# A change to a kernel

A Trainium2 kernel in raw Bass. Each change is traced through the code before it is run; then its result is given, and at the end why.

## The inputs

From the reference program:

~~~python
kernel_name = 'mk_gnn_preln_d2_gnn_r8_997d68'
~~~

The reference program's inputs, by name, type and shape:

~~~text
x: float32 [6250, 128]
src: int32 [100000]
dst: int32 [100000]
edge_attr_128: float32 [100000, 128]
L0_gnn_W1: float32 [2, 128, 128]
L0_gnn_b1: float32 [2, 128]
L0_gnn_gamma: float32 [2, 128]
L0_gnn_beta: float32 [2, 128]
L0_gnn_W2: float32 [2, 128, 128]
L0_gnn_b2: float32 [2, 128]
L1_gnn_w1a: float32 [128, 128]
L1_gnn_b1a: float32 [128]
L1_gnn_w1b: float32 [128, 128]
L1_gnn_b1b: float32 [128]
L1_gnn_eps1: float32 []
L1_gnn_w2a: float32 [128, 128]
L1_gnn_b2a: float32 [128]
L1_gnn_w2b: float32 [128, 128]
L1_gnn_b2b: float32 [128]
L1_gnn_eps2: float32 []
~~~

## The kernel

This version passes the check below. Parts that the changes do not touch are left out, as marked.

~~~python
from contextlib import ExitStack
from itertools import accumulate, groupby
from math import sqrt
import concourse.bass as bass
from concourse import mybir
ALU = mybir.AluOpType
ACT = mybir.ActivationFunctionType
AX_X = mybir.AxisListType.X
F32 = mybir.dt.float32
I32 = mybir.dt.int32
I16 = mybir.dt.int16
F16 = mybir.dt.float16
BF16 = mybir.dt.bfloat16
P = 128
NODES = 6250
EDGES = 100000
D = 128
EPP = 4
SUP = P * EPP
SUPERS = -(-EDGES // SUP)
TAIL_START = EDGES - SUP
OVERLAP = SUPERS * SUP - EDGES
SLOTS = 4
TURNS = SUPERS // SLOTS
HALVES = (range(0, 2), range(2, SLOTS))
WINDOWS = len(HALVES)
# ... lines 27 to 29 left out
PADDED = BLOCKS * P
# ... lines 31 to 33 left out
FIRST = P
SECOND = SUPERS - FIRST
LAST_BLOCK = NODES - (BLOCKS - 1) * P
# ... lines 37 to 56 stand in the diff
UNIT_SIZES = unit_sizes()
# ... lines 58 to 63 stand in the diff
    UNIT_RUNS.append((same[0], len(same), UNIT_END[same[0]] - n, n))
KEPT_TURNS = TURNS - SKIP
LEFT_PAIRS = KEPT_TURNS // 2
UPG = 12
KEPT = (LEFT_PAIRS + 1) * UPG
RING = 3
CELL_RING = 6
EDGE_TURNS = 2 * TURNS
RAW_TURNS = 2
ROW_SLOT = 2
ROW_TURNS = (25, TURNS - 1)
# ... lines 75 to 82 stand in the diff
    c0, c1 = LAYER_CHUNKS[layer], LAYER_CHUNKS[layer + 1]
    at = [c0 + (c1 - c0) * min(max(t - RAW_TURNS, 0), COUNT_TURNS) // COUNT_TURNS for t in (k, k + 1)]
    return range(at[0], at[1])
def slot_chunks(n, u):
# ... lines 87 to 93 stand in the diff
    return sum(not by_rows(t, u) for t in range(n % 2, n + 1, 2))
def hots(n):
    return sum(len(turn_chunks(t)) > 0 for t in range(n + 1))
MOST_CHUNKS = max(len(turn_chunks(n)) for n in range(EDGE_TURNS))
SPLIT = [(0, 13), (13, 25), (25, 37), (37, BLOCKS)]
HALF_B = SPLIT[1][1]
PARTS = 3
LN_EPS = 1e-5
BN_EPS = 1e-5
LAYERS = 4
# ... lines 104 to 110 stand in the diff
def group_cols(g):
    return g * GB * P, len(group_blocks(g)) * P
def real_cols(g):
    c0, n = group_cols(g)
    return min(n, NODES - c0)
def gnn_kernel(nc, x, src, dst, edge_attr, W1, b1, gamma, beta, W2, b2,
               w1a, b1a, w1b, b1b, eps1, w2a, b2a, w2b, b2b, eps2, out):
    with ExitStack() as ctx:
        ctx.enter_context(nc.allow_non_contiguous_dma(reason="columns of biases"))
        def sb(name, shape, dt=F32):
            return ctx.enter_context(nc.sbuf_tensor(name, shape, dt))
        def sem(name):
            return ctx.enter_context(nc.semaphore(name))
        count_store = nc.dram_tensor("count_store", [KEPT, P, CB], F16, kind="Internal").ap()
        table = nc.dram_tensor("node_table", [PADDED, D], F32, kind="Internal").ap()
        ident = sb("ident", [P, P])
# ... lines 127 to 132 stand in the diff
        bias_second = sb("bias_second", [P, LAYERS])
        bn_gamma = sb("bn_gamma", [P, 2])
        bn_beta = sb("bn_beta", [P, 2])
        bias_last = sb("bias_last", [P, D])
# ... lines 137 to 139 left out
        hid = sb("hid", [P, PADDED])
        raw = hid[:, 0:4 * SUP].bitcast(I32).rearrange("p (t e) -> p t e", t=4)
# ... lines 142 to 148 stand in the diff
        raw_neg_mean = hid[:, RAW0 + 9 * RAW_CHUNKS:RAW0 + 10 * RAW_CHUNKS]
        raw_var = hid[:, RAW0 + 10 * RAW_CHUNKS:RAW0 + 11 * RAW_CHUNKS]
        raw_rstd = hid[:, RAW0 + 11 * RAW_CHUNKS:RAW0 + 12 * RAW_CHUNKS]
        chunk_stat = sb("chunk_stat", [P, 2, 2 * EPP])
        win_stat = sb("win_stat", [P, 2, 3])
        src_all = sb("src_all", [P, SUPERS + SLOTS, EPP], I32)
        loc_all = sb("loc_all", [P, SUPERS, EPP])
# ... lines 156 to 171 stand in the diff
        rows_h = sb("rows_h", [P, BLOCKS, D])
        acc = sb("acc", [P, ACC])
        hid_rows = hid[:, :].rearrange("p (b d) -> p b d", d=D)
# ... lines 175 to 192 left out
        cells = cell_room[:, 0:CELL_RING * CB].rearrange("p (r c) -> p r c", c=CB)
        counts = [cell_room[:, 0:UPG * HALF_B * CW].rearrange("p (s c) -> p s c", s=UPG),
                  hid[:, :].bitcast(F16)[:, 0:UPG * (BLOCKS - HALF_B) * CW].rearrange("p (s c) -> p s c", s=UPG)]
        row_slot = sb("row_slot", [P, EPP * D])
        product = row_slot[:, 0:UPG * CW].rearrange("p (s c) -> p s c", s=UPG)
        count_out = sb("count_out", [P, 2, CB], F16)
        xp_room = sb("xp_room", [P, BLOCKS * PARTS * D], BF16)
        xp = xp_room[:, :].rearrange("p (b q d) -> p b q d", q=PARTS, d=D)
        w_rows = xp_room[:, 0:8 * D].bitcast(F32).rearrange("p (k d) -> p k d", d=D)
        src_hot = xp_room[:, 8 * D:(8 + 2 * MOST_CHUNKS) * D].bitcast(F16).rearrange("p (h j d) -> p h j d", h=2, d=D)
        LN0 = (8 + 2 * MOST_CHUNKS) * D
        ln_stats = xp_room[:, LN0:LN0 + 12 * BLOCKS].bitcast(F32).rearrange("p (b k) -> p b k", k=6)
        RING0 = LN0 + 5 * D
        ea = xp_room[:, RING0:RING0 + 2 * RING * SLOTS * EPP * D].bitcast(F32).rearrange(
            "p (t u j d) -> p t u j d", t=RING, u=SLOTS, j=EPP)
        psG = ctx.enter_context(nc.psum_tensor("psG", [P, 4, 512], F32))
        psA = ctx.enter_context(nc.psum_tensor("psA", [P, 4, 512], F32))
        iota_bank = psG[:, 2, :].bitcast(I16)
# ... lines 211 to 228 left out
        unit_step = sem("unit_step")
        shift_ready = sem("shift_ready")
        flag_turned = sem("flag_turned")
        shift_turned = sem("shift_turned")
        flag_ready = sem("flag_ready")
        chunks_turned = sem("chunks_turned")
        cell_shift_ready = sem("cell_shift_ready")
        cell_shift_turned = sem("cell_shift_turned")
# ... lines 237 to 242 stand in the diff
        centred = sem("centred")
# ... lines 244 to 281 left out
        windows_opened = sem("windows_opened")
        windows_cleared = sem("windows_cleared")
        edges_added = sem("edges_added")
        src_hot_ready = sem("src_hot_ready")
        cells_ready = sem("cells_ready")
        cells_used = sem("cells_used")
        count_evicted = sem("count_evicted")
        count_stored = [sem(f"count_stored{h}") for h in range(2)]
# ... lines 290 to 301 left out
        LAG = 2
        NSPLIT = len(SPLIT)
        CHUNK_ROWS = ((0, FIRST), (1, COUNTED - FIRST))
        STAT_COLS = ((0, 0, 0, 3, 2, 0), (1, 0, 3, 1, 0, 256), (2, 1, 0, 1, 1, 256), (3, 1, 1, 3, 3, 0))
        CHUNK_COLS = (((0, 0), (3, 400)), ((2, 0), (3, 432)))
# ... lines 307 to 309 left out
        def load_plan(eng):
            eng.wait_ge(plan_ready, 2)
# ... lines 312 to 326 left out
        def _(sp):
            def load_indices(arr, k, loaded):
                half = FIRST * SUP
                sp.dma_start(raw[:, k, :], arr[0:half].rearrange("(s e) -> s e", e=SUP)).then_inc(loaded, 16)
                sp.dma_start(raw[0:SECOND - 1, k + 1, :],
                             arr[half:half + (SECOND - 1) * SUP].rearrange("(s e) -> s e", e=SUP)).then_inc(loaded, 16)
                sp.dma_start(raw[SECOND - 1:SECOND, k + 1, :],
                             arr[TAIL_START:EDGES].rearrange("(s e) -> s e", s=1)).then_inc(loaded, 16)
            load_indices(src, 0, src_loaded)
            sp.wait_ge(pad_cleared, 1)
            for g in range(GROUPS):
# ... lines 338 to 341 left out
                else:
                    sp.dma_start(rows_x[0:LAST_BLOCK, b0, :], x[b0 * P:NODES, :]).then_inc(x_loaded[g], 16)
            load_indices(dst, 2, dst_loaded)
            for l in range(2):
                sp.dma_start(w_first[:, l, :], W1[l]).then_inc(params_loaded, 16)
                sp.dma_start(w_second[:, l, :], W2[l]).then_inc(params_loaded, 16)
# ... lines 348 to 369 left out
            def gather_rows(layer, t):
                for k, (first, used) in enumerate(zip(ROW_STARTS, ROW_TURNS)):
                    p0 = (t - first) * ROW_STEP
                    if not 0 <= p0 < P:
                        continue
                    if t == first:
                        sp.wait_ge(table_written, 16 * GROUPS * (layer + 1))
                        if layer or k:
                            last = (layer * TURNS + ROW_TURNS[k - 1] - (0 if k else TURNS)) * SLOTS + ROW_SLOT
                            sp.wait_ge(summed, last + 1)
# ... lines 380 to 387 left out
            def store_table(version):
                for g in range(GROUPS):
                    b0, nb = g * GB, len(group_blocks(g))
                    sp.wait_ge(rows_ready, version * LG + g + 1)
                    sp.dma_start(table_b[:, b0:b0 + nb, :], rows_h[:, b0:b0 + nb, :]).then_inc(table_written, 16)
            def edges(layer):
                for n in range(layer * TURNS, (layer + 1) * TURNS):
                    for k in units_in(turn_chunks(n)):
                        sp.wait_ge(count_evicted, k + 1)
                        sp.dma_start(count_store[k], count_out[:, k % 2, :]).then_inc(count_stored[k % 2], 16)
                    if n + RING < EDGE_TURNS:
                        sp.wait_ge(scattered[n % 2], sp.snap(rounds * (n // 2 + 1) + 1))
                        load_turn(n + RING)
                    gather_rows(layer, n % TURNS)
            def load_half(layer, k, h):
# ... lines 403 to 405 left out
                sp.wait_ge(counts_used[h], n)
# ... lines 407 to 409 left out
            def load_counts(layer):
                sp.wait_ge(parts_ready, (layer - 1) * NSPLIT)
# ... lines 412 to 419 left out
            rounds = load_rounds(sp)
            edges(0)
# ... lines 422 to 428 stand in the diff
            load_half(2, 0, 0)
# ... lines 430 to 434 left out
            for g in range(GROUPS):
                b0, nb = g * GB, len(group_blocks(g))
                sp.wait_ge(rows_ready, LAYERS * LG + g + 1)
# ... lines 438 to 440 left out
                else:
                    sp.dma_start(out[b0 * P:NODES, :], rows_h[0:LAST_BLOCK, b0, :]).then_inc(out_written, 16)
            sp.wait_ge(out_written, 16 * GROUPS)
        @block.gpsimd
        def _(pool):
# ... lines 446 to 448 left out
            nc.gpsimd.memset(ident[:, :], 0.0).then_inc(consts_made, 1)
            pool.wait_ge(consts_made, 3)
            nc.gpsimd.affine_select(out=ident[:, :], in_=ident[:, :], compare_op=ALU.not_equal, fill=1.0,
                                    base=0, pattern=[[-1, P]], channel_multiplier=1).then_inc(consts_made, 1)
            nc.gpsimd.iota(iota_c[:, :], pattern=[[1, IOTA]], base=0, channel_multiplier=0).then_inc(more_consts, 1)
# ... lines 454 to 459 stand in the diff
                    pool.wait_ge(table_written, 16 * GROUPS * 2)
                for n in range(layer * TURNS, (layer + 1) * TURNS):
                    if n == RAW_TURNS:
# ... lines 463 to 495 left out
        def _(act):
# ... lines 497 to 511 left out
            def centre_raw(n):
                act.wait_ge(raw_var_ready, n + 1)
                act.activation(raw_rstd, raw_var, ACT.Sqrt, bias=small_eps[:, 0:1]).then_inc(raw_std_ready, 1)
                for u in range(SLOTS):
                    for j in range(EPP):
                        c = u * EPP + j
                        last = act.activation(xg[:, n, u, j, :], xg[:, n, u, j, :], ACT.Relu, bias=raw_neg_mean[:, c:c + 1])
# ... lines 519 to 525 stand in the diff
                             ).then_inc(count_evicted, 1)
# ... lines 527 to 591 left out
            def hidden(layer, g):
                c0, w = group_cols(g)
                act.wait_ge(first_done, layer * LG + g + 1)
                bank = g % 4 if layer != 2 else g % 2
                act.activation(hid[:, c0:c0 + w], psG[:, bank, 0:w], ACT.Identity if layer < 2 else ACT.Relu,
                               bias=bias_first[:, layer:layer + 1]).then_inc(hid_ready, 1)
            def second_out(layer, g):
                c0, w = group_cols(g)
# ... lines 600 to 602 left out
            def rows_out(layer, g):
# ... lines 604 to 607 left out
                bank = g % 4 if layer != 2 else 2 + g % 2
                act.copy(rows_h[:, b0:b0 + nb, :], psG[:, bank, 0:nb * P].rearrange("p (b d) -> p b d", d=D)
                         ).then_inc(rows_ready, 1)
            def mlp(layer):
# ... lines 612 to 619 left out
                for g in range(GROUPS + behind):
                    if g < GROUPS and layer < 2:
                        c0, w = group_cols(g)
# ... lines 623 to 630 left out
            for g in range(GROUPS):
                c0, w = group_cols(g)
# ... lines 633 to 655 left out
        def _(dve):
            steps = [0]
            def link(ins):
                steps[0] += 1
                ins.then_inc(vec, 1)
                dve.wait_ge(vec, steps[0])
# ... lines 662 to 670 left out
            def norm_rows(q):
# ... lines 672 to 689 left out
                for g in range(GROUPS + LAG):
# ... lines 691 to 697 left out
                    if q == 1 and g >= LAG:
                        c0, w = group_cols(g - LAG)
# ... lines 700 to 702 left out
            def raw_statistics(n):
# ... lines 704 to 717 left out
                nc.vector.scalar_tensor_tensor(out=raw_var, in0=raw_tmp[:, 2, :], scalar=1.0 / D,
                                               in1=raw_var, op0=ALU.mult, op1=ALU.add).then_inc(raw_var_ready, 1)
# ... lines 720 to 750 left out
            def add_windows(layer, q, uses, adds):
# ... lines 752 to 754 left out
                for h, first in enumerate(firsts):
                    dve.wait_ge(window_added, dve.snap(adds + h + 1))
                    window_add(psG[:, q, h * WIN:(h + 1) * WIN], first, WIN).then_inc(window_added, 1)
# ... lines 758 to 761 left out
            def set_windows(n, r, rows, iota):
                q, super0 = n % 2, (n % TURNS) * SLOTS
                pair0 = super0 // 2
                nc.vector.tensor_scalar(first_i[:, q, :], pair_f[:, pair0:pair0 + WINDOWS],
                                        round_off[0:1, bass.DynSlice(r, 1)], float(NODES),
                                        ALU.add, ALU.min).then_inc(firsts_set[q], 1)
                loc = loc_all[:, super0:super0 + SLOTS, :].rearrange("p s j -> p (s j)")
                nc.vector.scalar_tensor_tensor(
# ... lines 770 to 773 left out
                    op0=ALU.subtract, op1=ALU.is_equal).then_inc(hot_set[q], 1)
            def chunk_rows(n):
                chunks = turn_chunks(n)
                if not chunks:
# ... lines 778 to 786 stand in the diff
                    src_lo_all[:, chunks[0]:chunks[-1] + 1].unsqueeze(2).broadcast_to((P, len(chunks), P)),
# ... lines 788 to 797 stand in the diff
                rows = xg[:, n % 2, u, :, :].rearrange("p j d -> p (j d)")
                if by_rows(n, u):
                    k, rows = ROW_TURNS.index(n % TURNS), row_slot[:, :]
                    dve.wait_ge(row_landed[k], 16 * SUP * (n // TURNS + 1))
                else:
# ... lines 803 to 815 stand in the diff
                            chunk_cells(c)
                        if n > RAW_TURNS:
# ... lines 818 to 820 left out
                            windows_of(layer, n, r, hot[:, n % 2, :, :, :])
# ... lines 822 to 827 stand in the diff
                with dve.Fori(0, rounds) as r:
# ... lines 829 to 834 left out
            def add_late_windows(q, uses, adds, firsts):
                dve.wait_ge(reduced[q], dve.snap(uses + 1))
                for h, first in enumerate(firsts):
                    dve.wait_ge(added, dve.snap(adds + (h + 1)))
                    window_add(psG[:, q, h * WIN:(h + 1) * WIN], first, WIN).then_inc(added, 1)
            def late_windows(layer, k, q):
# ... lines 841 to 844 left out
                with dve.Fori(0, rounds) as r:
                    uses = dve.snap(m + r)
                    add_late_windows(q, uses, dve.snap(r * WINDOWS + a), late_columns(q, uses))
                    nc.vector.tensor_scalar(first_i[:, q, :], pair_f[:, bass.DynSlice(pair0, WINDOWS)],
                                            round_off[0:1, bass.DynSlice(r, 1)], float(NODES),
                                            ALU.add, ALU.min).then_inc(firsts_ready[q], 1)
                    loc = loc_all[:, bass.DynSlice(super0, SLOTS), :].rearrange("p s j -> p (s j)")
                    nc.vector.scalar_tensor_tensor(
# ... lines 853 to 855 left out
                        op0=ALU.subtract, op1=ALU.is_equal).then_inc(hot_ready[q], 1)
            def add_units(layer, k, adds):
# ... lines 858 to 861 left out
                for w, first in enumerate(firsts):
                    dve.wait_ge(added, dve.snap(adds + (w + 1)))
                    window_add(product[:, w, :], first, CW).then_inc(added, 1)
            def counted_edges(layer):
# ... lines 866 to 876 left out
                end = dve.snap(pairs * pair_adds(rounds) + rounds * WINDOWS + before)
# ... lines 878 to 895 left out
            def mlp(layer):
                if layer < 2:
                    for g in range(GROUPS):
                        c0, _ = group_cols(g)
# ... lines 900 to 907 left out
                    nc.vector.tensor_tensor(bn_scale[:, :], bn_tmp[:, :], bn_gamma[:, layer:layer + 1], ALU.mult).then_inc(bn_step, 1)
                    dve.wait_ge(bn_step, 4 * layer + 3)
                    nc.vector.tensor_tensor(bn_tmp[:, :], bn_mv[:, 0:1], bn_scale[:, :], ALU.mult).then_inc(bn_step, 1)
                    dve.wait_ge(bn_step, 4 * layer + 4)
                    nc.vector.tensor_tensor(bn_shift[:, :], bn_beta[:, layer:layer + 1], bn_tmp[:, :], ALU.subtract).then_inc(bn_ready, 1)
# ... lines 913 to 933 left out
                else:
                    if layer == 2:
                        nc.vector.tensor_tensor(rows_x[:, :, :], rows_x[:, :, :],
                                                bias_last[:, :].unsqueeze(1).broadcast_to((P, BLOCKS, D)),
                                                ALU.add).then_inc(bias_added, 1)
                    behind = LAG + 1
                    for g in range(GROUPS + (behind if layer == 2 else 0)):
                        if g < GROUPS:
                            c0, w = group_cols(g)
                            dve.wait_ge(second_done, layer * LG + g + 1)
                            nc.vector.tensor_scalar(acc[:, c0:c0 + w], psA[:, g % 4, 0:w],
                                                    bias_second[:, layer:layer + 1], 0.0,
                                                    ALU.add, ALU.max).then_inc(next_ready, 1)
                        if layer == 2 and g >= behind:
                            c0, w = group_cols(g - behind)
                            dve.wait_ge(rows_turned, layer * LG + g - behind + 1)
                            nc.vector.tensor_scalar(acc[:, c0:c0 + w], acc[:, c0:c0 + w], one_eps[:, 1:2], None,
                                                    ALU.mult).then_inc(acc_scaled, 1)
# ... lines 952 to 958 left out
            for h, rows in halves:
# ... lines 960 to 971 stand in the diff
            for h, rows in halves:
# ... lines 973 to 982 left out
            link(nc.vector.tensor_tensor(pair_last_f[:, :], pair(last_f, 0, PAIRED), pair(last_f, 1, PAIRED), ALU.max))
            for k in range(2):
                nc.vector.tensor_tensor(pair(shift_f, k, PAIRED), pair(base_f, k, PAIRED), pair_f[:, :],
# ... lines 986 to 1028 stand in the diff
                nc.vector.tensor_copy(src_c[:, h * FIRST:h * FIRST + rows, :].rearrange("p s j -> p j s"),
                                      psG[:, bank, at:at + EPP * rows].rearrange("p (j s) -> p j s", j=EPP)).then_inc(src_cells, 1)
            dve.wait_ge(src_cells, 2)
            nc.vector.tensor_scalar(src_hi, src_c, P.bit_length() - 1, None, ALU.arith_shift_right).then_inc(src_cells, 1)
# ... lines 1033 to 1035 left out
            for h, rows in CHUNK_ROWS:
                bank, at = CHUNK_COLS[1][h]
                part = slice(h * FIRST, h * FIRST + rows)
                nc.vector.scalar_tensor_tensor(
# ... lines 1040 to 1042 left out
                    op0=ALU.mult, op1=ALU.add).then_inc(src_cells, 1)
            dve.wait_ge(src_cells, 6)
            dve.wait_ge(cell_shift_turned, 2)
            for bank in range(2):
                part = slice(bank * 512, min(CHUNKS, (bank + 1) * 512))
# ... lines 1048 to 1053 stand in the diff
            link(nc.vector.memset(loc_all[0:OVERLAP // EPP, SUPERS - 1, :], -1.0))
            dve.wait_ge(params_loaded, PARAMS)
            for k in range(2):
                link(nc.vector.tensor_scalar(one_eps[:, k:k + 1], eps_col[:, k:k + 1], 1.0, None, ALU.add))
            rounds = load_rounds(dve)
            for q in range(2):
# ... lines 1060 to 1066 stand in the diff
                    dve.wait_ge(consts_made, 4)
                elif layer == 1:
# ... lines 1069 to 1081 left out
        def _(pe):
# ... lines 1083 to 1097 left out
            def turn_rows(q):
                for g in range(GROUPS):
# ... lines 1100 to 1102 left out
                    for k, b in enumerate(group_blocks(g)):
                        last = nc.tensor.transpose(psG[:, g % 4, k * P:(k + 1) * P], rows_h[:, b, :], ident[:, :])
                    last.then_inc(cols_turned, 1)
# ... lines 1106 to 1124 stand in the diff
                with pe.Fori(0, rounds) as r:
                    pe.wait_ge(hot_set[q], pe.snap(rounds * (n // 2) + r + (spare_sets(layer, q) + 1)))
# ... lines 1127 to 1132 left out
                                    psG[:, q, h * WIN:(h + 1) * WIN], ea[:, t, u, j, :], rows[:, u, j, :],
                                    start=(u == slots[0] and j == 0), stop=(u == slots[-1] and j == EPP - 1))
# ... lines 1135 to 1140 stand in the diff
                out_cols = psA[:, 0, 0:UPG * CW].rearrange("p (s c) -> p s c", s=UPG)
                g = pe.snap(k + groups_before(layer, pairs) + 1)
# ... lines 1143 to 1175 left out
            def mlp(layer):
                if layer < 2:
                    pe.wait_ge(window_added, pe.snap(rounds * ((layer + 1) * TURNS * WINDOWS) + ((layer + 1) * 2 * WINDOWS + 1)))
                    pe.wait_ge(count_evicted, LAYER_UNITS[layer])
# ... lines 1180 to 1203 left out
            def first_product(layer, g, bank, banks):
                c0, w = group_cols(g)
# ... lines 1206 to 1209 left out
            def second_product(layer, g):
                c0, w = group_cols(g)
# ... lines 1212 to 1245 left out
            for h, rows in CHUNK_ROWS:
                for k, m, j, nj, bank, at in STAT_COLS:
                    for i in range(nj):
                        c0 = at + i * COUNTED + h * FIRST
                        col = m * EPP + j + i
# ... lines 1251 to 1257 stand in the diff
                             ).then_inc(shift_turned, 1)
            pe.wait_ge(loc_ready, 2)
            for k in range(2):
                for h, rows in CHUNK_ROWS:
                    bank, at = CHUNK_COLS[k][h]
                    for j in range(EPP):
                        last = nc.tensor.transpose(psG[:, bank, at + j * rows:at + (j + 1) * rows],
                                                   flt[0:rows, 2 * k + h, j * P:(j + 1) * P], ident[0:rows, 0:rows])
                last.then_inc(chunks_turned, 1)
# ... lines 1267 to 1276 stand in the diff
                if layer < 2:
# ... lines 1278 to 1303 left out
~~~

## The check

Each version is built for the chip and then run in the instruction-level simulator with its race detector on. The run must end, and the outputs must be finite and agree with the reference within bounds. A version can fail by a data race, a semaphore race, a deadlock, NaN or inf, wrong values, a read of memory that it has not written, or a refusal by the build. The simulator fills memory that was never written with NaN and refuses most reads of bytes that still belong to an earlier tile.

## Change 1, to the kernel above

~~~diff
--- before.py
+++ after.py
@@ -37,20 +37,25 @@
 SKIP = 34
 COUNTED = SKIP * SLOTS
 CHUNKS = COUNTED * EPP
-CW = 40
+CW = 38
+HALF = P // 2
+HALVES_OF = 2 * CHUNKS
 CB = BLOCKS * CW
 CBANKS = -(-CB // 512)
-IOTA = CB // 2
+IOTA = (CB // 2 + 3) // 4 * 4
+CELL_PARTS = ((0, IOTA), (IOTA, CB))
 def unit_sizes():
     sizes, c = [], 0
-    while c < CHUNKS:
+    while c < HALVES_OF:
         n = 1
-        while n < 16 and c + n < CHUNKS:
-            a, b = c * P / EDGES, (c + n + 1) * P / EDGES
+        while n < 32 and c + n < HALVES_OF:
+            a, b = c * HALF / EDGES, (c + n + 1) * HALF / EDGES
             degree = EDGES / (NODES * (a + b))
-            if NODES * (b * b - a * a) + 1 + 0.9 * sqrt((n + 1) * P) / degree > CW - 1:
+            if NODES * (b * b - a * a) + 1 + sqrt((n + 1) * HALF) / degree > CW - 1:
                 break
             n += 1
+        if c < CHUNKS <= c + n:
+            n -= (c + n) % 2
         sizes.append(n)
         c += n
     return sizes
@@ -58,6 +63,9 @@
 UNITS = len(UNIT_SIZES)
 UNIT_END = list(accumulate(UNIT_SIZES))
 UNIT_OF = [k for k, n in enumerate(UNIT_SIZES) for _ in range(n)]
+PIECES = [[(0, P)] if UNIT_OF[2 * c] == UNIT_OF[2 * c + 1] else [(0, HALF), (HALF, P)] for c in range(CHUNKS)]
+USED_AFTER = list(accumulate(map(len, PIECES)))
+UNIT_USED = [USED_AFTER[(e - 1) // 2] - e % 2 for e in UNIT_END]
 UNIT_RUNS = []
 for n, same in groupby(range(UNITS), key=lambda k: UNIT_SIZES[k]):
     same = list(same)
@@ -75,8 +83,8 @@
 ROW_STARTS = (2, 26)
 ROW_STEP = 6
 RAW_CHUNKS = SLOTS * EPP
-LAYER_UNITS = [min(range(UNITS), key=lambda k: abs(2 * UNIT_END[k] - CHUNKS)) + 1, UNITS]
-LAYER_CHUNKS = [0] + [UNIT_END[k - 1] for k in LAYER_UNITS]
+LAYER_UNITS = [min((k for k in range(UNITS) if UNIT_END[k] % 2 == 0), key=lambda k: abs(UNIT_END[k] - CHUNKS)) + 1, UNITS]
+LAYER_CHUNKS = [0] + [UNIT_END[k - 1] // 2 for k in LAYER_UNITS]
 COUNT_TURNS = TURNS - 1 - RAW_TURNS
 def turn_chunks(n):
     layer, k = divmod(n, TURNS)
@@ -87,7 +95,7 @@
     chunks = turn_chunks(n)
     return [c for i, c in enumerate(chunks) if 1 + i * (SLOTS - 1) // len(chunks) == u]
 def units_in(chunks):
-    return [UNIT_OF[c] for c in chunks if c + 1 in UNIT_END]
+    return [UNIT_OF[e] for c in chunks for e in (2 * c, 2 * c + 1) if e + 1 in UNIT_END]
 def by_rows(n, u):
     return u == ROW_SLOT and n % TURNS in ROW_TURNS
 def landed(n, u):
@@ -104,7 +112,7 @@
 assert TURNS % 2 == 1 and 2 * SLOTS * EPP * WIN <= CELL_RING * CB
 assert SUPERS % SLOTS == 0 and OVERLAP % EPP == 0 and SECOND <= P
 assert FIRST <= COUNTED < SUPERS and UNITS == KEPT and KEPT_TURNS % 2 == 1 and SKIP % 2 == 0
-assert CB % 2 == 0 and IOTA <= 1024 and MOST_CHUNKS <= CELL_RING and EPP * D == 512
+assert CB % 2 == 0 and CB - IOTA <= IOTA <= 1024 and MOST_CHUNKS <= CELL_RING and EPP * D == 512
 assert CBANKS == 4 and UPG * CW <= 512 and HALF_B * UPG >= CELL_RING * BLOCKS // 2
 def group_blocks(g):
     return range(g * GB, min((g + 1) * GB, BLOCKS))
@@ -127,6 +135,7 @@
         iota_c = sb("iota_c", [P, IOTA], I16)
         round_off = sb("round_off", [P, BLOCKS + 1])
         ones_row = sb("ones_row", [1, P])
+        half_rows = sb("half_rows", [1, 2, P])
         w_first = sb("w_first", [P, LAYERS, D])
         w_second = sb("w_second", [P, LAYERS, D])
         bias_first = sb("bias_first", [P, LAYERS])
@@ -142,7 +151,7 @@
         flt = hid[:, 4 * SUP:8 * SUP].rearrange("p (t e) -> p t e", t=4)
         src_c = hid[:, 8 * SUP:8 * SUP + CHUNKS].bitcast(I32).rearrange("p (s j) -> p s j", j=EPP)
         src_hi = hid[:, 8 * SUP + CHUNKS:8 * SUP + 2 * CHUNKS].bitcast(I32).rearrange("p (s j) -> p s j", j=EPP)
-        cell_shift_f = hid[0:1, 8 * SUP + 2 * CHUNKS:8 * SUP + 3 * CHUNKS]
+        edge_cell = hid[:, 8 * SUP:8 * SUP + CHUNKS]
         RAW0 = 8 * SUP + 3 * CHUNKS + SUPERS
         raw_stats = hid[:, RAW0:RAW0 + 6 * RAW_CHUNKS].rearrange("p (c k) -> p c k", k=6)
         raw_tmp = hid[:, RAW0 + 6 * RAW_CHUNKS:RAW0 + 9 * RAW_CHUNKS].rearrange("p (k c) -> p k c", k=3)
@@ -156,16 +165,18 @@
         base_f = hid[0:1, 8 * SUP + 3 * CHUNKS:8 * SUP + 3 * CHUNKS + SUPERS]
         pair_f = sb("pair_f", [1, PAIRED])
         spare = hid[0:1, 0:4 * SUP]
-        unit_f = spare[:, 0:3 * KEPT].rearrange("o (k s) -> o k s", k=3)
+        unit_f = spare[:, 0:KEPT]
         unit_i = sb("unit_i", [1, KEPT], I32)
         shift_f = spare[:, SUP:SUP + SUPERS]
         last_f = spare[:, SUP + SUPERS:SUP + 2 * SUPERS]
         pair_last_f = spare[:, 0:PAIRED]
         reached_f = spare[:, PAIRED:PAIRED + BLOCKS]
-        chunk_f = spare[:, SUP + 2 * SUPERS:SUP + 2 * SUPERS + 2 * CHUNKS].rearrange("o (m c) -> o m c", m=2)
+        chunk_f = spare[:, SUP + 2 * SUPERS:SUP + 2 * SUPERS + HALVES_OF]
+        cell_shift_f = chunk_f
         plan_f = sb("plan_f", [1, 4])
         plan_i = sb("plan_i", [1, 4], I32)
         use_counts = sb("use_counts", [P, 1])
+        fit_max = sb("fit_max", [P, 1])
         cell_all = sb("cell_all", [P, CHUNKS])
         src_lo_all = sb("src_lo_all", [P, CHUNKS])
         rows_x = sb("rows_x", [P, BLOCKS, D])
@@ -237,6 +248,8 @@
         rounds_ready = sem("rounds_ready")
         more_consts = sem("more_consts")
         plan_ready = sem("plan_ready")
+        fit_step = sem("fit_step")
+        fit_turned = sem("fit_turned")
         vec = sem("vec")
         ln_var_ready = sem("ln_var_ready")
         ln_std_ready = sem("ln_std_ready")
@@ -422,7 +435,7 @@
             store_table(1)
             edges(1)
             skipped, pairs, use = load_plan(sp)
-            sp.wait_ge(cells_used, CHUNKS)
+            sp.wait_ge(cells_used, USED_AFTER[-1])
             sp.wait_ge(hot_set[1], sp.snap(rounds * TURNS + 1))
             for h in range(2):
                 sp.wait_ge(count_stored[h], 16 * len(range(h, UNITS, 2)))
@@ -454,6 +467,10 @@
             nc.gpsimd.iota(round_off[:, :], pattern=[[WIN, BLOCKS + 1]], base=0, channel_multiplier=0,
                            allow_small_or_imprecise_dtypes=True).then_inc(more_consts, 1)
             nc.gpsimd.memset(ones_row[:, :], 1.0).then_inc(more_consts, 1)
+            nc.gpsimd.memset(half_rows[:, 0, 0:HALF], 1.0).then_inc(more_consts, 1)
+            nc.gpsimd.memset(half_rows[:, 0, HALF:P], 0.0).then_inc(more_consts, 1)
+            nc.gpsimd.memset(half_rows[:, 1, 0:HALF], 0.0).then_inc(more_consts, 1)
+            nc.gpsimd.memset(half_rows[:, 1, HALF:P], 1.0).then_inc(more_consts, 1)
             pool.wait_ge(src_ready, 2)
             for layer in range(2):
                 if layer == 1:
@@ -519,7 +536,7 @@
                     last.then_inc(raw_centred, 1)
             def units_out(chunks):
                 for k in units_in(chunks):
-                    act.wait_ge(cells_used, UNIT_END[k])
+                    act.wait_ge(cells_used, UNIT_USED[k])
                     if k >= 2:
                         act.wait_ge(count_stored[k % 2], 16 * (k // 2))
                     act.copy(count_out[:, k % 2, :], psA[:, :, :].rearrange("p k c -> p (k c)")[:, 0:CB]
@@ -778,9 +795,9 @@
                     return
                 slot = hots(n) % 2
                 if n >= 2 and turn_chunks(n - 2):
-                    dve.wait_ge(cells_used, turn_chunks(n - 2)[-1] + 1)
+                    dve.wait_ge(cells_used, USED_AFTER[turn_chunks(n - 2)[-1]])
                 elif hots(n) > 2:
-                    dve.wait_ge(cells_used, [c for t in range(n - RAW_TURNS) for c in turn_chunks(t)][-1] + 1)
+                    dve.wait_ge(cells_used, USED_AFTER[[c for t in range(n - RAW_TURNS) for c in turn_chunks(t)][-1]])
                 nc.vector.tensor_tensor(
                     src_hot[:, slot, 0:len(chunks), :],
                     iota_bank[:, 0:P].unsqueeze(1).broadcast_to((P, len(chunks), P)),
@@ -788,10 +805,10 @@
                     ALU.is_equal).then_inc(src_hot_ready, 1)
             def chunk_cells(c):
                 if c >= CELL_RING:
-                    dve.wait_ge(cells_used, c - CELL_RING + 1)
-                for h in range(2):
-                    nc.vector.tensor_scalar(cells[:, c % CELL_RING, h * IOTA:(h + 1) * IOTA], iota_bank[:, 0:IOTA],
-                                            float(h * IOTA), cell_all[:, c:c + 1], ALU.add, ALU.is_equal
+                    dve.wait_ge(cells_used, USED_AFTER[c - CELL_RING])
+                for c0, c1 in CELL_PARTS:
+                    nc.vector.tensor_scalar(cells[:, c % CELL_RING, c0:c1], iota_bank[:, 0:c1 - c0],
+                                            float(c0), cell_all[:, c:c + 1], ALU.add, ALU.is_equal
                                             ).then_inc(cells_ready, 1)
             def slot_sum(n, u):
                 dve.wait_ge(ea_staged, (n - RAW_TURNS) * SLOTS + u + 1)
@@ -803,13 +820,23 @@
                     dve.wait_ge(gathered[n % 2][u], 16 * EPP * landed(n, u))
                 nc.vector.tensor_tensor(ea[:, n % RING, u, :, :].rearrange("p j d -> p (j d)"), ea_stage, rows,
                                         ALU.add).then_inc(summed, 1)
+            def choose_plan():
+                dve.wait_ge(fit_turned, 1)
+                nc.vector.tensor_reduce(plan_f[:, 2:3], psA[0:1, 3, 0:P], AX_X, ALU.max).then_inc(fit_step, 1)
+                dve.wait_ge(fit_step, 3)
+                nc.vector.tensor_scalar(plan_f[:, 3:4], plan_f[:, 2:3], float(CW), None, ALU.is_lt).then_inc(flag_ready, 1)
+                dve.wait_ge(flag_ready, 1)
+                nc.vector.tensor_copy(plan_i[:, 3:4], plan_f[:, 3:4])
+                nc.vector.tensor_scalar(plan_i[:, 1:2], plan_f[:, 3:4], float(SKIP), None, ALU.mult).then_inc(plan_ready, 1)
+                nc.vector.tensor_scalar(plan_i[:, 2:3], plan_f[:, 3:4], -float(SKIP // 2), float(TURNS // 2), ALU.mult,
+                                        ALU.add).then_inc(plan_ready, 1)
             def edges(layer):
                 clear_windows(layer)
                 final = (layer + 1) * TURNS - 1
                 for n in range(layer * TURNS, final + 1):
                     chunk_rows(n)
                     if n == final:
-                        dve.wait_ge(cells_used, LAYER_CHUNKS[layer + 1])
+                        dve.wait_ge(cells_used, USED_AFTER[LAYER_CHUNKS[layer + 1] - 1])
                         windows_of(layer, n, dve.snap(rounds * 0), last_hot)
                     for u in range(SLOTS):
                         for c in slot_chunks(n, u):
@@ -822,6 +849,10 @@
                     if n == 0:
                         for u in range(SLOTS):
                             slot_sum(RAW_TURNS, u)
+                        choose_plan()
+                    elif n == 1:
+                        dve.wait_ge(flag_turned, 1)
+                        nc.vector.tensor_copy(use_counts[:, :], psA[:, 2, 0:1]).then_inc(flag_ready, 1)
                 q = 1 - final % 2
                 add_windows(layer, q, dve.snap(rounds * ((final + 2 - q) // 2)),
                             dve.snap(rounds * (final * WINDOWS) + (2 * layer + 1) * WINDOWS))
@@ -960,12 +991,11 @@
                 f = flt[0:rows, 2 + h, :]
                 st = win_stat[0:rows, h, :]
                 chunk = chunk_stat[0:rows, h, :]
-                by_chunk = f.rearrange("p (j e) -> p j e", j=EPP)
+                by_half = f.rearrange("p (j e) -> p j e", e=HALF)
                 link(nc.vector.tensor_copy(f, raw[0:rows, 2 + h, :]))
-                nc.vector.tensor_reduce(chunk[:, 0:EPP], by_chunk, AX_X, ALU.min)
-                link(nc.vector.tensor_reduce(chunk[:, EPP:2 * EPP], by_chunk, AX_X, ALU.max))
-                nc.vector.tensor_reduce(st[:, 0:1], chunk[:, 0:EPP], AX_X, ALU.min)
-                link(nc.vector.tensor_reduce(st[:, 1:2], chunk[:, EPP:2 * EPP], AX_X, ALU.max))
+                nc.vector.tensor_reduce(st[:, 1:2], f, AX_X, ALU.max)
+                link(nc.vector.tensor_reduce(chunk, by_half, AX_X, ALU.min))
+                link(nc.vector.tensor_reduce(st[:, 0:1], chunk, AX_X, ALU.min))
                 nc.vector.tensor_tensor(st[:, 2:3], st[:, 1:2], st[:, 0:1], ALU.subtract).then_inc(stat_ready, 1)
                 nc.vector.tensor_scalar(f, f, st[:, 0:1], None, ALU.subtract).then_inc(loc_float, 1)
             raw_statistics(0)
@@ -986,43 +1016,32 @@
                                         ALU.subtract).then_inc(shift_ready, 1)
             link(nc.vector.tensor_tensor(pair_last_f[:, :], pair_last_f[:, :], pair_f[:, :], ALU.subtract))
             link(nc.vector.tensor_reduce(plan_f[:, 0:1], pair_last_f[:, :], AX_X, ALU.max))
-            dve.wait_ge(more_consts, 3)
+            dve.wait_ge(more_consts, 7)
             link(nc.vector.tensor_scalar(reached_f[:, :], round_off[0:1, 0:BLOCKS], plan_f[:, 0:1], None, ALU.is_le))
             link(nc.vector.tensor_reduce(plan_f[:, 1:2], reached_f[:, :], AX_X, ALU.add))
             nc.vector.tensor_copy(plan_i[:, 0:1], plan_f[:, 1:2]).then_inc(rounds_ready, 1)
             raw_sums(0)
             raw_statistics(1)
-            by_super = chunk_f[:, :, :].rearrange("o m (s j) -> o m s j", j=EPP)
+            by_super = chunk_f.rearrange("o (s j) -> o s j", j=2 * EPP)
             for k, m, j, nj, bank, at in STAT_COLS:
-                nc.vector.tensor_copy(by_super[:, m, :, j:j + nj],
+                nc.vector.tensor_copy(by_super[:, :, m * EPP + j:m * EPP + j + nj],
                                       psA[0:1, bank, at:at + nj * COUNTED].rearrange("o (j s) -> o s j", j=nj)
                                       ).then_inc(unit_step, 1)
             dve.wait_ge(unit_step, len(STAT_COLS))
             for k0, nk, c0, m in UNIT_RUNS:
-                for k, op in ((0, ALU.min), (1, ALU.max)):
-                    nc.vector.tensor_reduce(unit_f[:, k, k0:k0 + nk],
-                                            chunk_f[:, k, c0:c0 + nk * m].rearrange("o (u c) -> o u c", c=m), AX_X, op
-                                            ).then_inc(unit_step, 1)
-            dve.wait_ge(unit_step, len(STAT_COLS) + 2 * len(UNIT_RUNS))
+                nc.vector.tensor_reduce(unit_f[:, k0:k0 + nk],
+                                        chunk_f[:, c0:c0 + nk * m].rearrange("o (u c) -> o u c", c=m), AX_X, ALU.min
+                                        ).then_inc(unit_step, 1)
+            dve.wait_ge(unit_step, len(STAT_COLS) + len(UNIT_RUNS))
             for k0, nk, c0, m in UNIT_RUNS:
                 nc.vector.tensor_copy(cell_shift_f[:, c0:c0 + nk * m].rearrange("o (u c) -> o u c", c=m),
-                                      unit_f[:, 0, k0:k0 + nk].unsqueeze(2).broadcast_to((1, nk, m))).then_inc(unit_step, 1)
-            nc.vector.tensor_copy(unit_i[:, :], unit_f[:, 0, :])
-            nc.vector.tensor_tensor(unit_f[:, 2, :], unit_f[:, 1, :], unit_f[:, 0, :], ALU.subtract).then_inc(unit_step, 1)
-            dve.wait_ge(unit_step, len(STAT_COLS) + 3 * len(UNIT_RUNS) + 1)
-            nc.vector.tensor_tensor(cell_shift_f.rearrange("o (s j) -> o s j", j=EPP),
-                                    base_f[:, 0:COUNTED].unsqueeze(2).broadcast_to((1, COUNTED, EPP)),
-                                    cell_shift_f.rearrange("o (s j) -> o s j", j=EPP), ALU.subtract).then_inc(cell_shift_ready, 1)
-            link(nc.vector.tensor_reduce(plan_f[:, 2:3], unit_f[:, 2, :], AX_X, ALU.max))
-            nc.vector.tensor_scalar(plan_f[:, 3:4], plan_f[:, 2:3], float(CW), None, ALU.is_lt).then_inc(flag_ready, 1)
-            dve.wait_ge(flag_ready, 1)
-            nc.vector.tensor_copy(plan_i[:, 3:4], plan_f[:, 3:4])
-            nc.vector.tensor_scalar(plan_i[:, 1:2], plan_f[:, 3:4], float(SKIP), None, ALU.mult).then_inc(plan_ready, 1)
-            nc.vector.tensor_scalar(plan_i[:, 2:3], plan_f[:, 3:4], -float(SKIP // 2), float(TURNS // 2), ALU.mult,
-                                    ALU.add).then_inc(plan_ready, 1)
+                                      unit_f[:, k0:k0 + nk].unsqueeze(2).broadcast_to((1, nk, m))).then_inc(unit_step, 1)
+            nc.vector.tensor_copy(unit_i[:, :], unit_f).then_inc(unit_step, 1)
+            dve.wait_ge(unit_step, len(STAT_COLS) + 2 * len(UNIT_RUNS) + 1)
+            nc.vector.tensor_tensor(cell_shift_f.rearrange("o (s j) -> o s j", j=2 * EPP),
+                                    base_f[:, 0:COUNTED].unsqueeze(2).broadcast_to((1, COUNTED, 2 * EPP)),
+                                    cell_shift_f.rearrange("o (s j) -> o s j", j=2 * EPP), ALU.subtract).then_inc(cell_shift_ready, 1)
             raw_sums(1)
-            dve.wait_ge(flag_turned, 1)
-            nc.vector.tensor_copy(use_counts[:, :], psA[:, 2, 0:1]).then_inc(flag_ready, 1)
             dve.wait_ge(chunks_turned, 2)
             for h, rows in CHUNK_ROWS:
                 bank, at = CHUNK_COLS[0][h]
@@ -1048,6 +1067,10 @@
                 nc.vector.tensor_tensor(cell_all[:, part], cell_all[:, part], psA[:, bank, 0:part.stop - part.start],
                                         ALU.add).then_inc(src_cells, 1)
             dve.wait_ge(src_cells, 8)
+            nc.vector.scalar_tensor_tensor(out=edge_cell, in0=src_hi.rearrange("p s j -> p (s j)"), scalar=-float(CW),
+                                           in1=cell_all[:, :], op0=ALU.mult, op1=ALU.add).then_inc(fit_step, 1)
+            dve.wait_ge(fit_step, 1)
+            nc.vector.tensor_reduce(fit_max[:, :], edge_cell, AX_X, ALU.max).then_inc(fit_step, 1)
             dve.wait_ge(shift_turned, 1)
             link(nc.vector.tensor_tensor(loc_all[:, :, :], loc_all[:, :, :],
                                          psG[:, 1, 0:SUPERS].unsqueeze(2).broadcast_to((P, SUPERS, EPP)), ALU.add))
@@ -1060,7 +1083,7 @@
                 dve.sem_inc(firsts_set[q], 1)
                 dve.sem_inc(firsts_ready[q], 1)
             dve.sem_inc(window_added, 1)
-            dve.wait_ge(more_consts, 3)
+            dve.wait_ge(more_consts, 7)
             for layer in range(LAYERS):
                 if layer in (0, 2):
                     dve.wait_ge(cols_ready, (layer // 2 + 1) * LG)
@@ -1106,19 +1129,21 @@
             def build_counts(n):
                 chunks = turn_chunks(n)
                 for i, c in enumerate(chunks):
-                    k = UNIT_OF[c]
-                    first, end = UNIT_END[k] - UNIT_SIZES[k], UNIT_END[k]
                     if i == 0:
                         pe.wait_ge(src_hot_ready, hots(n))
-                    if c == first and k > 0:
-                        pe.wait_ge(count_evicted, k)
-                    pe.wait_ge(cells_ready, 2 * (c + 1))
-                    for bank in range(CBANKS):
-                        c0 = bank * 512
-                        w = min(512, CB - c0)
-                        last = nc.tensor.matmul(psA[:, bank, 0:w], src_hot[:, hots(n) % 2, i, :],
-                                                cells[:, c % CELL_RING, c0:c0 + w], start=(c == first), stop=(c == end - 1))
-                    last.then_inc(cells_used, 1)
+                    for p0, p1 in PIECES[c]:
+                        k = UNIT_OF[2 * c + p0 // HALF]
+                        first = 2 * c + p0 // HALF == UNIT_END[k] - UNIT_SIZES[k]
+                        end = 2 * c + p1 // HALF == UNIT_END[k]
+                        if first and k > 0:
+                            pe.wait_ge(count_evicted, k)
+                        pe.wait_ge(cells_ready, 2 * (c + 1))
+                        for bank in range(CBANKS):
+                            c0 = bank * 512
+                            w = min(512, CB - c0)
+                            last = nc.tensor.matmul(psA[:, bank, 0:w], src_hot[p0:p1, hots(n) % 2, i, :],
+                                                    cells[p0:p1, c % CELL_RING, c0:c0 + w], start=first, stop=end)
+                        last.then_inc(cells_used, 1)
             def edge_windows(layer, n):
                 q, t = n % 2, n % RING
                 rows = last_hot if n == (layer + 1) * TURNS - 1 else hot[:, q, :, :, :]
@@ -1135,6 +1160,12 @@
                     last.then_inc(scattered[q], 1)
             def edges(layer):
                 for n in range(layer * TURNS, (layer + 1) * TURNS):
+                    if n == 1:
+                        pe.wait_ge(flag_ready, 1)
+                        nc.tensor.matmul(psA[:, 2, 0:1], ones_row[0:1, :], plan_f[0:1, 3:4], start=True, stop=True
+                                         ).then_inc(flag_turned, 1)
+                    elif n == RAW_TURNS:
+                        pe.wait_ge(flag_ready, 2)
                     build_counts(n)
                     edge_windows(layer, n)
             def multiply_counts(layer, k, h):
@@ -1251,7 +1282,7 @@
                         last = nc.tensor.matmul(psA[0:1, bank, c0:c0 + rows], chunk_stat[0:rows, h, col:col + 1],
                                                 ident[0:rows, 0:rows], start=(h == 0), stop=True, skip_group_check=True)
             last.then_inc(base_turned, 1)
-            pe.wait_ge(more_consts, 3)
+            pe.wait_ge(more_consts, 7)
             pe.wait_ge(shift_ready, 2)
             pe.wait_ge(weights_ready, 4)
             nc.tensor.matmul(psG[:, 1, 0:SUPERS], ones_row[0:1, :], shift_f[0:1, :], start=True, stop=True
@@ -1267,10 +1298,13 @@
             pe.wait_ge(cell_shift_ready, 1)
             for bank in range(2):
                 part = slice(bank * 512, min(CHUNKS, (bank + 1) * 512))
-                nc.tensor.matmul(psA[:, bank, 0:part.stop - part.start], ones_row[0:1, :], cell_shift_f[0:1, part],
-                                 start=True, stop=True).then_inc(cell_shift_turned, 1)
-            pe.wait_ge(flag_ready, 1)
-            nc.tensor.matmul(psA[:, 2, 0:1], ones_row[0:1, :], plan_f[0:1, 3:4], start=True, stop=True).then_inc(flag_turned, 1)
+                for h in range(2):
+                    last = nc.tensor.matmul(psA[:, bank, 0:part.stop - part.start], half_rows[0:1, h, :],
+                                            cell_shift_f.rearrange("o (c h) -> o c h", h=2)[0:1, part, h],
+                                            start=(h == 0), stop=(h == 1))
+                last.then_inc(cell_shift_turned, 1)
+            pe.wait_ge(fit_step, 2)
+            nc.tensor.matmul(psA[0:1, 3, 0:P], fit_max[:, :], ident[:, :], start=True, stop=True).then_inc(fit_turned, 1)
             pe.wait_ge(weights_ready, 4)
             rounds = load_rounds(pe)
             for layer in range(LAYERS):
~~~

### Trace

**1. Hunks in order.**
- Constants: `CW` becomes 38, units are counted in half chunks of 64 edges, and `IOTA` and `CELL_PARTS` change.
- `PIECES`, `USED_AFTER`, `UNIT_USED`, `LAYER_UNITS`, `LAYER_CHUNKS` and `units_in` are re-indexed, and the asserts change.
- Tiles: `half_rows` and `fit_max` are new. `edge_cell` lies over `src_c`, `unit_f` is flat, and `cell_shift_f` is `chunk_f`.
- Semaphores `fit_step` and `fit_turned` are new.
- SP, ACT and DVE wait on new `cells_used` values.
- GpSimd: four more memsets, so `more_consts` reaches 7.
- DVE: `choose_plan` at n == 0, the flag copy at n == 1, half-chunk statistics, and the fit reduction.
- PE: split matmuls, two-part shift matmuls into psA banks 0 and 1, a fit matmul into bank 3, and the flag matmul into bank 2 at n == 1.

**2. Does `UNITS == KEPT` still hold?** BLOCKS = 49, SUPERS = 196, TURNS = 49, CHUNKS = 544, `HALVES_OF` = 1088. KEPT = (15 // 2 + 1) * 12 = 96. With m = n + 1 the break test reduces to (4m + 0.5√m)(2c + m) > 56250.
- m = 32 is allowed to c = 198, so seven units reach 224. Then 28, 25, 23, 22, 20, 19, 18, 17 reach 396 (15 units).
- 16, 16, 15, 15, 14, 14, 13, 13, 13, 12 reach 537 (25 units). The next 12 would reach 549, and the parity line makes it 11, to 548 (26).
- One 12 reaches 560 (27), five 11s 615 (32), six 10s 675 (38), eight 9s 747 (46), twelve 8s 843 (58).
- Sevens are allowed to c = 955, so seventeen reach 962 (75). Sixes are allowed throughout: 126 / 6 = 21 units, to 1088 (96).

The count is 96, so the assert holds.

**3. Other sizes.** CB = 1862 and CBANKS = 4. IOTA = 932, and the parts are 932 and 930 wide, so `CB - IOTA <= IOTA <= 1024` holds. UPG * CW = 456. The even end nearest 544 is 548, giving `LAYER_UNITS` = [26, 96] and `LAYER_CHUNKS` = [0, 274, 544]. With COUNT_TURNS = 46 a turn has at most six chunks, equal to CELL_RING. `half_rows` adds 1 KiB per partition and `fit_max` 4 bytes, while `iota_c`, `count_out` and `cell_room` shrink; SBUF use does not grow.

**4. Do the half statistics land in the right column?** `by_half` is [rows, 8, 64], reduced into the eight columns of `chunk`. PE reads `col = m * EPP + j + i`, and DVE copies to `by_super[:, :, m * EPP + j:...]` with j = 8. Tuple (1,0,3,1,0,256) gives half 3 and (3,1,1,3,3,0) gives halves 5 to 7. These agree. `st[:, 1:2]` is read two linked instructions later, so its value has settled.

**5. Does aliasing `cell_shift_f` on `chunk_f` destroy unread minima?** `chunk_f` occupies 904 to 1992 of `spare`, below 2048 and past `last_f`. The reductions finish at `wait_ge(unit_step, len(STAT_COLS) + len(UNIT_RUNS))` before the copies overwrite it. The copies and `unit_i` are awaited at 4 + 2R + 1, R being the number of runs. `unit_f` covers columns 0 to 96, over `pair_last_f`, whose reads were linked earlier. The last subtraction is in place element by element.

**6. Shift matmuls.** For bank 0, h = 0 has `start` and adds even entries on partitions 0–63 and zeros elsewhere; h = 1 adds odd entries on 64–127. Each bank closes its group before the next. The strided fp32 moving operand starts element-aligned. `half_rows` is written by GpSimd before `more_consts` reaches 7, and PE printed `pe.wait_ge(more_consts, 7)` earlier. Since 7 is the total, all memsets are covered. Bank reads by the STAT copies precede `cell_shift_ready`.

**7. Fit.** `cell_all` is src_hi * CW plus the offset from the unit's first node, so `edge_cell` leaves the offset. It overwrites `src_c`; is that still needed? Its readers come before VectorE's last `src_cells` increments, and `wait_ge(src_cells, 8)` comes first. `src_hi` starts 544 columns later, so nothing overlaps. `fit_step` 1 orders the reduction, and 2 releases PE. The matmul of `fit_max` [128, 1] with `ident` gives [1, 128] in bank 3, whose statistics DVE already read. DVE's `fit_step` wait of 3 is met only by its own third increment.

**8. Can the moved plan deadlock?** PE raises `fit_turned` before its layer loop, so `choose_plan` at the end of DVE turn 0 can proceed, after the same `slot_sum(RAW_TURNS, u)` calls as before. It raises `flag_ready` to 1. PE, done with `edge_windows(0, 0)`, takes that at n == 1, multiplies, and raises `flag_turned`. DVE consumes it at the end of turn 1 and raises `flag_ready` to 2. PE waits for 2 at n == 2 before `build_counts`. Nothing printed makes DVE turn 0 wait on PE turn 1. SP's `load_plan` follows `edges(1)`; other callers are left out.

**9. Are psA banks 2 and 3 held across turns 0 and 1?** `turn_chunks` gives nothing for turns 0 and 1, since `max(t - RAW_TURNS, 0)` is 0 at both ends, so neither `build_counts` nor `units_out` touches psA. Windows use psG. The first count matmul follows `flag_ready` 2, after both DVE reads. No bank conflict appears.

**10. Split chunks.** The first odd end is 277: chunk 138 has pieces (0, 64) and (64, 128). The first piece gets `stop` for unit 8; the second has `start` for unit 9 and waits `count_evicted` 9. `UNIT_USED[8]` is `USED_AFTER[138] - 1`, exactly the first piece, so ACT evicts without needing the second. For even ends such as 224 it is `USED_AFTER[111]`. The last is `USED_AFTER[543]`.

**11. Row tiles.** The Trainium skill warns in its PSUM page that different row tiles must not write one bank together. The two halves are rows 0–63 and 64–127 and do hit the same banks. They always belong to different units, so `if first and k > 0: pe.wait_ge(count_evicted, k)` places a completed ACT read between them. Neighbours with all 128 rows share row groups with either half. Start partitions 0 and 64 are legal.

**12. Ring reuse.** DVE waits `USED_AFTER[c - CELL_RING]`, which counts both pieces of a split chunk, and `src_hot` waits likewise. Could finishing a split chunk now stall a turn? With five or six chunks per turn, the last two share slot 3, so an eviction already had to occur within that group. Where ACT calls `units_out` is left out. At the layer's end, 548 is even and `USED_AFTER[273]` covers everything before `last_hot` reuses the cells.

**13. Cells.** The second part compares iota 0..929 plus 932 with `cell_all`, covering 932 to 1861 exactly. Offsets past 37 make `is_lt` choose the fallback.

**14. Weighing.** No fault is found. The riskiest access is the second-half matmul into banks just closed by the first half, closed by the `count_evicted` wait. The remaining doubt lies in the unseen ACT order and `load_plan` calls. The forecast is a pass.

Verdict before the run: it passes the check (chance of passing: 86 in 100).

### Result

The version failed with a data race.

~~~text
PsumBankConflict: PSUM bank conflict (core 0): PE WRITE(psA) and the earlier PE WRITE(psA) both use PSUM bank 4, partitions 0-31, and nothing orders them: the earlier instruction is PE instruction #2352 and engine PE is only synchronized with PE instructions through #2351. PSUM collision: two Tensor Engine matmuls from different row tiles (stationary operands at SBUF partitions 64 and 0, tiling mode 64x128) write the same PSUM bank quadrant (partitions 0-127 and 0-127) without ordering. The PE array runs different row tiles of one tiling mode concurrently; on trn2 this is NRT error 1004 (PSUM_COLLISION) at 4 or more fp32 columns per matmul and silently wrong sums at 1-2 columns.
Prior Instruction I-39150 :  PE Matmult wait:S[cells_ready]>=616 out=[dt.float32@psA_set:[[2048, 128], [1, 512]]] in=[dt.float16@cell_room_set+731462:[[11400, 64], [1, 512]], dt.float16@xp_room_set+1205760:[[18816, 64], [1, 128]]] start_tensor_calc=True stop_tensor_calc=False tile_size=(64, 128) tile_position=(64, 0) 
Current Instruction I-39217 :  PE Matmult wait:S[cells_ready]>=626 out=[dt.float32@psA_set:[[2048, 128], [1, 512]]] in=[dt.float16@cell_room_set:[[11400, 64], [1, 512]], dt.float16@xp_room_set+2176:[[18816, 64], [1, 128]]] start_tensor_calc=False stop_tensor_calc=True tile_size=(64, 128) tile_position=(0, 0) 
~~~

## Trying a fix

The message names two writes to PSUM bank 4, which is `psA` bank 0. `cells_ready` 616 is chunk 307, whose rows from 64 start the unit of halves 615 to 624; 626 is chunk 312, whose rows from 0 stop it. Step 11 checked halves of different units only; a unit with both ends odd holds both row tiles. `count_evicted` orders only its start. `chunk_cells` waits `USED_AFTER[c - CELL_RING]`, so `cells_ready` for chunk 312 reaches back only to chunk 306. The split by `PIECES[c]` set this off; the units of ten and eight halves with odd ends share it. This repair completes the opening piece before the closing one. `build_counts` makes every such write, so a wait there on `cells_used` covers all of them.

~~~diff
--- before.py
+++ after.py
@@ -1138,4 +1138,6 @@
                         if first and k > 0:
                             pe.wait_ge(count_evicted, k)
+                        if p1 == HALF:
+                            pe.wait_ge(cells_used, USED_AFTER[(UNIT_END[k] - UNIT_SIZES[k]) // 2])
                         pe.wait_ge(cells_ready, 2 * (c + 1))
                         for bank in range(CBANKS):
~~~

For chunk 312 the new wait asks for `USED_AFTER[307]`, which counts the opening piece, so all its bank writes are complete. Only PE raises `cells_used`, and the counted increments precede the wait, so neither a deadlock nor a semaphore race follows; every unit spans several chunks. No tile grows. The opposite order, rows from 0 then from 64, keeps its eviction wait. What remains is a fault in later turns or in the count products, which the stopped run may have hidden. Chance of passing: 86 in 100.

The patched version passed the check.

The run confirms that the added `cells_used` wait clears the reported conflict and that no later fault was hidden; the patched version was not run on a chip. It cures the fault at its source: the opening piece is complete before the closing piece. The wait also runs where it is not needed, for units that open on an even half and for units that the ring already orders. It keeps the half-chunk units. That only PE raises `cells_used` is read from the printed lines; some lines are left out. No other printed place needs mending.

## Why change 1 failed

The Trainium skill's PSUM page gives the rule: different row tiles may not write one bank at once, and software must order them. Before the change, `src_hot[:, hots(n) % 2, i, :]` used all 128 rows, so the count matmuls used no differing row tiles.

Chip harm is not settled: sixteen full-row count matmuls and a turn's window matmuls lie between, and TensorE's page has matmuls start and complete in program order.

The trace in hindsight. Step 11 found the right hazard and closed it wrongly. "They always belong to different units" is true of the two halves of one split chunk, not of halves of different chunks. Step 2 had already listed an end at 615 followed by "six 10s 675", so units with both ends odd were in view. Following one such unit from its first piece to its last, and asking which wait reaches back to the first, would have shown the gap.

Step 12 also errs: with five chunks, `1 + i * (SLOTS - 1) // len(chunks)` gives slots 1, 1, 2, 2, 3, so the last two share a slot only with six.

To carry over. When a change splits matmul operands into row tiles that write one PSUM bank, check every pair of writes from different row tiles of one tiling mode to the same bank and quadrants, in one accumulation group or across groups, not only adjacent pieces, and find the wait, direct or through other waits, or the explicit drain, that orders each pair.
